# A change to a kernel

A Trainium2 kernel in raw Bass. Each change is traced through the code before it is run; then its result is given, and at the end why.

## The inputs

From the reference program:

~~~python
kernel_name = 'mk_xattn_ffn_d4_seqx_r8_3784f4'
~~~

The reference program's inputs, by name, type and shape:

~~~text
x: float32 [8, 256, 128]
ctx_1024: float32 [8, 512, 128]
fside_BxS2_0: float32 [8, 512]
mask_Bx1xSxS2_ik0: int32 [8, 1, 256, 512]
mask_BxS2_bf1: bool [8, 512]
L0_ffn_router_w: float32 [16, 128]
L0_ffn_router_b: float32 [16]
L0_ffn_w1: float32 [512, 128]
L0_ffn_b1: float32 [512]
L0_ffn_w2: float32 [128, 512]
L0_ffn_b2: float32 [128]
L1_xattn_Wv: float32 [128, 128]
L1_xattn_Wk: float32 [128, 128]
L1_xattn_Wq: float32 [128, 128]
L1_xattn_Wo: float32 [128, 128]
L1_xattn_bo: float32 [128]
L1_ffn_norm1_w: float32 [128]
L1_ffn_w1: float32 [512, 128]
L1_ffn_act_scale: float32 [1]
L1_ffn_act_bias: float32 [1]
L1_ffn_norm2_w: float32 [512]
L1_ffn_w2: float32 [128, 512]
L2_xattn_Wq: float32 [1024, 128]
L2_xattn_Wkv: float32 [2048, 128]
L2_xattn_Wout: float32 [128, 1024]
L2_xattn_b_out: float32 [128]
L2_ffn_wqkv: float32 [2, 128, 1536]
L2_ffn_q_scale: float32 [2, 64]
L2_ffn_k_scale: float32 [2, 64]
L2_ffn_wo: float32 [2, 512, 128]
L2_ffn_ln_g: float32 [2, 128]
L2_ffn_ln_b: float32 [2, 128]
L2_ffn_w1: float32 [2, 128, 682]
L2_ffn_b1: float32 [2, 682]
L2_ffn_w2: float32 [2, 341, 128]
L2_ffn_b2: float32 [2, 128]
L3_xattn_wq: float32 [128, 128]
L3_xattn_bq: float32 [128]
L3_xattn_wk: float32 [128, 128]
L3_xattn_bk: float32 [128]
L3_xattn_wv: float32 [128, 128]
L3_xattn_bv: float32 [128]
L3_xattn_wo: float32 [128, 128]
L3_xattn_bo: float32 [128]
L3_ffn_clip_x: float32 [1]
L3_ffn_clip_down: float32 [1]
L3_ffn_w_gate: float32 [352, 128]
L3_ffn_w_up: float32 [352, 128]
L3_ffn_w_down: float32 [128, 352]
~~~

## The kernel

This version passes the check below. Parts that the changes do not touch are left out, as marked.

~~~python
import numpy as np
import concourse.bass as bass
from concourse import mybir
from contextlib import ExitStack
F32 = mybir.dt.float32
BF16 = mybir.dt.bfloat16
I32 = mybir.dt.int32
U8 = mybir.dt.uint8
ACT = mybir.ActivationFunctionType
ALU = mybir.AluOpType
AX = mybir.AxisListType
P = 128
B = 8
D = 128
S = 256
KV = 512
# ... lines 17 to 26 left out
        self.sem = ctx.enter_context(nc.semaphore(name))
        self.before = 0
# ... lines 29 to 59 left out
class Machine:
    def __init__(self, nc, ctx, dram):
# ... lines 62 to 104 left out
        self.max_spread = sig("max_spread")
# ... lines 106 to 160 left out
        self.step = sig("step")
# ... lines 162 to 166 left out
def sbuf(m, ctx, name, shape, dt=F32):
    return ctx.enter_context(m.nc.sbuf_tensor(name, shape, dt))
def psum(m, ctx, name, shape, dt=F32):
    return ctx.enter_context(m.nc.psum_tensor(name, shape, dt))
CONSTS = [("minus_half", 64), ("ident", P), ("spread4", 4 * P), ("spread2", 8 * P),
          ("ones", P), ("band", 3 * P), ("shift", P), ("last", P),
# ... lines 173 to 213 left out
    def __init__(self, m, ctx, tiles, tag, buffers=2, dummies=0):
# ... lines 215 to 253 left out
def l0_cross_attention(m):
    nc, d, x, k = m.nc, m.dram, m.x, m.consts
    with ExitStack() as ctx:
# ... lines 257 to 266 left out
        ring = Ring([psum(m, ctx, f"ring{n}_l0x", [P, 512]) for n in range(2)], m.filled, m.drained, 0, lead=TURNS)
        first = lambda f: (0, 0, f - ring.lead)
        s_ps = [psum(m, ctx, f"s_ps{j}_l0x", [P, KV]) for j in range(TPB)]
        t_ps = [psum(m, ctx, f"t_ps{j}_l0x", [P, KV]) for j in range(TPB)]
        y_ps = [psum(m, ctx, f"y_ps{u}_l0x", [P, TPB * D]) for u in range(2)]
        with nc.Block() as block:
# ... lines 273 to 287 left out
            def _(dve):
# ... lines 289 to 294 left out
                with dve.Fori(0, PAIRS) as i:
                    for u in range(2):
                        b = 2 * i + u
                        for j in range(TPB):
                            dve.wait_ge(*m.turned.after(TPB * b + j + 1))
                            dve.tensor_copy(pT[j][:].rearrange("p c t -> p (c t)"), t_ps[j][:]).then_inc(m.turned_copied.sem, 1)
# ... lines 301 to 305 left out
                        for j in range(TPB):
                            ins = dve.scalar_tensor_tensor(out=x[:, TPB * b + j, :], in0=y_ps[u][:, j * D:(j + 1) * D],
# ... lines 308 to 332 left out
            def _(pe):
# ... lines 334 to 343 left out
                with pe.Fori(0, PAIRS) as i:
                    for u in range(2):
                        b = 2 * i + u
                        pe.wait_ge(*m.streamed[1 - u].after(32 * (i + u + 1)))
                        for j in range(TPB):
                            pe.wait_ge(*m.probs_ready.after(TPB * b + j + 1))
                            pe.wait_ge(*m.turned_copied.after(TPB * b + j - 1))
                            for c in range(CPB):
                                ins = pe.transpose(t_ps[j][:, c * P:(c + 1) * P], probs[j][:, c * P:(c + 1) * P], k["ident"])
# ... lines 353 to 355 left out
                        for j in range(TPB):
                            pe.wait_ge(*m.turned_copied.after(TPB * b + j + 1))
                            for c in range(CPB):
                                ins = pe.matmul(y_ps[u][:, j * D:(j + 1) * D], pT[j][:, c, :], rows[:, bass.ds(CPB * b + c, 1), :],
# ... lines 360 to 367 left out
def stay_awake(m, pe, out, n):
    k = m.consts
    for i in range(n):
        pe.matmul(out, k["ident_bf"], k["spread4_bf"][:, 0:out.shape[1]], start=(i == 0), stop=(i == n - 1))
# ... lines 372 to 383 left out
def l0_block_ffn(m):
# ... lines 385 to 391 left out
    T, BT = B * S, 512
    STEPS, TS = T // BT, BT // P
    with ExitStack() as ctx:
# ... lines 395 to 405 left out
        yT = [sb(f"yT{u}", [P, BT]) for u in range(2)]
# ... lines 407 to 410 left out
        ring = Ring([psum(m, ctx, f"ring{n}_l0f", [P, BT]) for n in range(4)], m.filled, m.drained, HC // 2, lead=TURNS + 1)
        first = lambda f: (0, 0, f - ring.lead)
        yT_ps = [psum(m, ctx, f"yT_ps{u}_l0f", [P, BT]) for u in range(2)]
        y_ps = [psum(m, ctx, f"y_ps{u}_l0f", [P, BT]) for u in range(2)]
        assert STEPS == PAIRS
        with nc.Block() as block:
# ... lines 417 to 434 left out
            def _(dve):
# ... lines 436 to 458 left out
                with dve.Fori(0, STEPS) as i:
                    for c in range(HC):
                        cols = hT[:, c, bass.ds(i * BT, BT)]
                        dve.wait_ge(*ring.full(i, 0, SPREAD + c))
                        dve.tensor_tensor(cols, ring.bank(0, SPREAD + c)[:], cols, ALU.mult).then_inc(ring.drains(0, SPREAD + c), 1)
                with dve.Fori(0, STEPS // 2) as i:
                    for u in range(2):
                        dve.wait_ge(*m.turned.after(2 * i + u + 1))
                        tiles = x[:, bass.ds(TS * (2 * i + u), TS), :]
                        dve.tensor_tensor(tiles, y_ps[u][:].rearrange("p (t d) -> p t d", d=D), tiles, ALU.add)\
                            .then_inc(m.x_updated.sem, 1)
                dve.wait_ge(*m.x_updated.after(STEPS))
            @block.scalar
            def _(act):
                turn_all(m, None, act, ring, first, None, xnT)
                keys.scalar(act, [t[:] for t in y_ps])
                act.wait_ge(*m.loaded.after(16 * (5 + HC)))
                with act.Fori(0, STEPS) as i:
                    for c in range(HC):
                        act.wait_ge(*ring.full(i, 0, HID + c))
                        act.activation(hT[:, c, bass.ds(i * BT, BT)], ring.bank(0, HID + c)[:], ACT.Relu, bias=b1[:, c:c + 1])\
                            .then_inc(ring.drains(0, HID + c), 1)
                act.wait_ge(*m.zeroed.after(1))
                for w in range(2):
                    act.wait_ge(*ring.full(0, 0, CHOICE + w))
                    act.activation(chosenT[0:NB, w * T // 2:(w + 1) * T // 2], ring.bank(0, CHOICE + w)[0:NB, :].bitcast(BF16), ACT.Copy)\
                        .then_inc(ring.drains(0, CHOICE + w), 1)
                with act.Fori(0, STEPS // 2) as i:
                    for u in range(2):
                        act.wait_ge(*m.pv_done.after(2 * i + u + 1))
# ... lines 489 to 494 stand in the diff
                at = first(LOGIT)
                pe.wait_ge(*ring.free(*at))
                for f in range(TURNS):
                    pe.wait_ge(*ring.empty(*first(f)))
                for j in range(NT):
                    out = ring.bank(*at[1:])[:, j * NB:(j + 1) * NB]
                    ins = pe.matmul(out, xnT[:, j * P:(j + 1) * P], router[:], start=True, stop=True)
                ins.then_inc(ring.fills(*at[1:]), 1)
                with pe.Fori(0, STEPS) as i:
                    for c in range(HC):
                        pe.wait_ge(*ring.free(i, 0, HID + c))
                        pe.matmul(ring.bank(0, HID + c)[:], w1[:, c * P:(c + 1) * P], xnT[:, bass.ds(i * BT, BT)], start=True, stop=True)\
                            .then_inc(ring.fills(0, HID + c), 1)
                pe.wait_ge(*m.mask_ready.after(1))
                for w in range(2):
                    at = (0, 0, CHOICE + w)
                    pe.wait_ge(*ring.free(*at))
                    bank = ring.bank(*at[1:])[:].bitcast(BF16)
                    for j in range(NT // 2):
                        ins = pe.transpose(bank[0:NB, j * P:(j + 1) * P], chosen[:, w * NT // 2 + j, :], k["ident_bf"])
                    ins.then_inc(ring.fills(*at[1:]), 1)
                for w in range(2):
                    pe.wait_ge(*ring.empty(0, 0, CHOICE + w))
                with pe.Fori(0, STEPS) as i:
                    for c in range(HC):
                        pe.wait_ge(*ring.free(i, 0, SPREAD + c))
                        pe.matmul(ring.bank(0, SPREAD + c)[:], k["spread4_bf"][:, c * P:(c + 1) * P], chosenT[:, bass.ds(i * BT, BT)],
                                  start=True, stop=True).then_inc(ring.fills(0, SPREAD + c), 1)
                with pe.Fori(0, STEPS // 2) as i:
                    for u in range(2):
                        for c in range(HC):
                            pe.wait_ge(*ring.empty(2 * i + u, 0, SPREAD + c))
                        for c in range(HC):
                            ins = pe.matmul(yT_ps[u][:], w2[:, c, :], hT[:, c, bass.ds((2 * i + u) * BT, BT)], start=(c == 0),
                                            stop=(c == HC - 1))
                        ins.then_inc(m.pv_done.sem, 1)
                    for u in range(2):
# ... lines 532 to 534 left out
                        for t in range(TS):
                            ins = pe.transpose(y_ps[u][:, t * D:(t + 1) * D], yT[u][:, t * P:(t + 1) * P], k["ident"])
# ... lines 537 to 551 left out
class FirstKeys:
    STACK = [(0, 0, 0), (8, 0, 1), (16, 1, 0), (24, 1, 1), (32, 0, 2), (40, 2, 0)]
    def __init__(self, m, tag, biased):
# ... lines 555 to 565 left out
        self.ones = sb("ones", [3, KV], BF16)
# ... lines 567 to 585 left out
    def move(self, sp):
# ... lines 587 to 590 left out
        for b in range(2):
            if b == 0:
                sp.wait_ge(*self.ones_set)
                for kT in self.kT:
                    for r in (self.ones_row, 64 + self.ones_row):
                        sp.dma_start(kT[r:r + 3, :, :], self.ones[:].unsqueeze(1).to_broadcast([3, HEADS // 2, KV]))\
# ... lines 597 to 624 left out
    def gpsimd(self, pool):
        m = self.m
        pool.memset(self.zero[:], 0.0).then_inc(m.first_keys_zeroed.sem, 1)
        pool.memset(self.ones[:], 1.0).then_inc(m.first_keys_ones.sem, 1)
# ... lines 629 to 645 left out
def pair_attention(m, tag, wq, wk, wv, wo, bo, bq=None, bk=None, bv=None, mask=None, mask_t=None, key_bias=None, follow=None):
    nc, d, x, k = m.nc, m.dram, m.x, m.consts
    HD, PP = D // HEADS, HEADS // 2
    T = B * PP
# ... lines 650 to 676 left out
    with ExitStack() as ctx:
# ... lines 678 to 713 left out
        st_ps = [psum(m, ctx, f"st_ps{n}_{tag}", [P, 2, 512]) for n in range(2)]
        s_ps = [psum(m, ctx, f"s_ps{n}_{tag}", [P, KV]) for n in range(2)]
        pv_ps = psum(m, ctx, f"pv_ps_{tag}", [P, 512])
        misc = psum(m, ctx, f"misc_{tag}", [P, 512])
# ... lines 718 to 733 left out
        with nc.Block() as block:
            @block.sync
            def _(sp):
# ... lines 737 to 764 left out
                def set_ones(n):
                    for w in range(2):
                        if n == 2:
                            sp.dma_start(kT[n][64 * w + R1:64 * w + R2, :, :], first.ones[:].unsqueeze(1).to_broadcast([3, PP, KV]))\
                                .then_inc(m.stack_landed[n].sem, 16)
                        if biased:
                            sp.dma_start(q[n][64 * w + 48:64 * w + 51, :, :], first.ones[:, 0:S].unsqueeze(1).to_broadcast([3, PP, S]))\
# ... lines 772 to 903 left out
            def _(dve):
# ... lines 905 to 954 left out
                if bv is not None:
                    dve.wait_ge(*m.loaded.after(NLOAD))
                    dve.tensor_scalar(bv_all[:], k["ones"], bv_s[:, 0:1], None, ALU.mult).then_inc(m.ready_made.sem, 1)
# ... lines 958 to 1047 left out
            def _(pe):
# ... lines 1049 to 1134 left out
                stay_awake(m, pe, pv_ps[:], 5)
                fill(XT, 0, 0)
                fill(Q, 0, 0)
                if bv is not None:
                    stay_awake(m, pe, pv_ps[:], 6)
                pe.wait_ge(*m.loaded.after(NLOAD))
                pe.wait_ge(*is_drained(Q, 0, 0))
                if bv is None:
                    pe.matmul(misc[:, 0:D], k["ones"][0:1, :], bo_s[:], start=True, stop=True).then_inc(m.bo_turned.sem, 1)
                else:
                    pe.wait_ge(*m.ready_made.after(2))
                    pe.matmul(misc[:, 0:D], k["ones"][0:1, :], bo_s[:], start=True, stop=False)
                    pe.matmul(misc[:, 0:D], bv_all[:], wo_s[:], start=False, stop=True).then_inc(m.bo_turned.sem, 1)
                stay_awake(m, pe, pv_ps[:], 18 if bv is None else 9)
                for t in range(-LEAD, LAST_SLOT + 1):
                    for j in range(2):
                        if -LEAD < t < 0:
                            stay_awake(m, pe, pv_ps[:], 1)
# ... lines 1153 to 1214 left out
class FirstBits:
    EPS_NORM, EPS_Q, QMAX = 1e-8, 1e-5, 127.0
# ... lines 1217 to 1281 left out
    def scales(self, dve, b):
# ... lines 1283 to 1288 left out
        dve.tensor_scalar(am, am, self.EPS_Q, None, ALU.max).then_inc(m.bits_step.sem, 1)
# ... lines 1290 to 1305 left out
class FirstLocal:
# ... lines 1307 to 1325 left out
    def load(self, sp, layer):
        m, d = self.m, self.m.dram
        sp.dma_start(self.wqkv[:], d["L2_ffn_wqkv"][layer]).then_inc(m.local_loaded.sem, 16)
        for w, name in enumerate(("L2_ffn_q_scale", "L2_ffn_k_scale")):
            sp.dma_start(self.scales[:, w, :], d[name][layer].partition_broadcast(P)).then_inc(m.local_loaded.sem, 16)
# ... lines 1331 to 1408 left out
def wide_attention(m):
# ... lines 1410 to 1433 left out
    before = [(XT, 0, 0), (Q, 0, 0)]
# ... lines 1435 to 1439 left out
    with ExitStack() as ctx:
# ... lines 1441 to 1459 left out
        inv_rest, nothing = sb("inv_rest", [P, TPB * HEADS]), sb("nothing", [P, TPB * HEADS])
# ... lines 1461 to 1466 left out
        ring = [psum(m, ctx, f"ring{n}_l2x", [P, 512]) for n in range(RING)]
        s_ps = [psum(m, ctx, f"s_ps{n}_l2x", [P, KV]) for n in range(2)]
        t_ps = [psum(m, ctx, f"t_ps{n}_l2x", [P, KV]) for n in range(2)]
        bank = lambda job: ring[number[job] % RING]
# ... lines 1471 to 1483 left out
        with nc.Block() as block:
# ... lines 1485 to 1533 left out
            def _(dve):
# ... lines 1535 to 1615 left out
                for b in range(B):
                    for s in range(STEPS):
# ... lines 1618 to 1621 left out
                        for c in (2 * s, 2 * s + 1):
# ... lines 1623 to 1626 left out
                            dve.tensor_copy(pT[g % 2][:, hh, :, j * P:(j + 1) * P], t_ps[c % 2][:].rearrange("p (c t) -> p c t", t=P))\
# ... lines 1628 to 1690 left out
            def _(pe):
# ... lines 1692 to 1750 left out
                                                stop=(g == NG - 1))
                    ins.then_inc(fills(job), 1)
                def scores(b, s):
                    if s == 0 and b > 0:
                        for of in queries(b):
                            pe.wait_ge(*empty(of))
                    if (b, s) > (0, 0):
                        pe.wait_ge(*m.max_ready.after(UNITS * b + 2 * s))
                    if (b, s) == (0, 1):
                        for of in between:
                            pe.wait_ge(*empty(of))
                    for n in (2 * s, 2 * s + 1):
                        g, j, hh = unit(n)
                        rows = slice(hd * hh, hd * (hh + 1))
                        pe.matmul(s_ps[n % 2][:], q[b % 2][rows, g, j * P:(j + 1) * P], kT[b % 2][rows, g, :], start=True, stop=True)\
                            .then_inc(m.scores_ready.sem, 1)
                def turn_probs(b, s):
                    pe.wait_ge(*m.probs_ready.after(UNITS * b + 2 * s + 2))
                    for n in (2 * s, 2 * s + 1):
                        if (b, s) > (0, 0):
                            pe.wait_ge(*m.unit_copied[n % 2].after(STEPS * b + s))
# ... lines 1772 to 1777 stand in the diff
                scores(0, 0)
                for job in between:
                    fill(job)
                for b in range(B):
                    for s in range(STEPS):
                        if ahead(b, s)[0] < B:
                            scores(*ahead(b, s))
                        turn_probs(b, s)
                        for job in steps[b, s]:
                            fill(job)
                for job in behind:
                    fill(job)
        for n in range(RING):
            for s in (m.filled[n], m.drained[n]):
                s.before += len(range(n, len(jobs), RING))
        for s, n in ((m.loaded, 16), (m.step, 1), (m.ready_made, 1), (m.mask_landed[0], 16), (m.bias_loaded, 16),
                     (m.row_stats, NT), (m.row_moments, NT), (m.var_eps, 2), (m.row_rstd, 2), (m.normed, NT),
                     (m.streamed[0], 16 * (B // 2 - 1)), (m.streamed[1], 16 * (B // 2)), (m.mask_ready, B),
                     (m.bias_added, B), (m.scores_ready, UNITS * B), (m.max_ready, UNITS * B), (m.probs_ready, UNITS * B), (m.turned, UNITS * B),
                     (m.unit_copied[0], STEPS * B), (m.unit_copied[1], STEPS * B),
                     (m.sums_inverted, B), (m.inv_step, 3 * B), (m.inv_split, B), (m.zeroed, 1), (m.out_stats, NT), (m.out_moments, NT),
# ... lines 1799 to 1805 left out
class FirstQuant:
    I, QMAX = 352, 127.0
    ROWS = [min(P, 352 - c * P) for c in range(-(-352 // P))]
    NC, LAST = len(ROWS), ROWS[-1]
    def __init__(self, m):
        local, NC, I = m.local, self.NC, self.I
# ... lines 1812 to 1837 left out
        m, x, step = self.m, self.m.x, self.m.quant_step
# ... lines 1839 to 1861 left out
        m, w, wd, NC, LAST, QMAX = self.m, self.w, self.wd, self.NC, self.LAST, self.QMAX
        wscale, dscale = self.wscale, self.dscale
        rows = lambda n, c: w[0:self.ROWS[c], n, c, :]
        step = m.quant_step
# ... lines 1866 to 1909 left out
        m, NC = self.m, self.NC
# ... lines 1911 to 1918 left out
def l1_bit_ffn(m):
    nc, d, x, k = m.nc, m.dram, m.x, m.consts
    H = 512
    HC = H // P
    STEPS = 4
    TS = NT // STEPS
    EPS_NORM, EPS_Q, QMAX = FirstBits.EPS_NORM, FirstBits.EPS_Q, FirstBits.QMAX
    pairs, bits = m.first_pairs, m.first_bits
    pairs.extend()
    with ExitStack() as ctx:
        sb = lambda name, shape, dt=F32: sbuf(m, ctx, f"{name}_l1f", shape, dt)
        w, am_x = bits.w, bits.am
        wq = sb("wq", [P, 2, H], BF16)
        n2w = sb("n2w", [P, H])
        gain, offset = sb("gain", [P, 1]), sb("offset", [P, 1])
        wsum, wmean, wscale = sb("wsum", [P, 2]), sb("wmean", [P, 2]), sb("wscale", [P, 2])
        cc_x, ss, ms, rr, am, iv, qs, cc = [sb(name, [P, NT]) for name in ("cc_x", "ss", "ms", "rr", "am", "iv", "qs", "cc")]
        junk = sb("junk", [P, TS, H])
        xqT = sb("xqT", [P, NT * P], BF16)
        h, hr, hq = sb("h", [P, NT, H]), sb("hr", [P, NT, H]), sb("hq", [P, NT, H], BF16)
        hqT = sb("hqT", [P, NT, H], BF16)
# ... lines 1940 to 1946 stand in the diff
        for i in range(STEPS):
            jobs += [("hidden", TS * i + j) for j in range(TS)]
            lo = (VALUES if i < 2 else KEYS)[0] + TS * (i % 2)
            jobs += [("pairs", n) for n in range(lo, lo + TS)]
        number = {job: n for n, job in enumerate(jobs)}
        with nc.Block() as block:
            @block.sync
            def _(sp):
                for dst, src in ((n2w[:], d["L1_ffn_norm2_w"][0, :].partition_broadcast(P)),
                                 (gain[:], d["L1_ffn_act_scale"][0, :].partition_broadcast(P)),
                                 (offset[:], d["L1_ffn_act_bias"][0, :].partition_broadcast(P))):
                    sp.dma_start(dst, src).then_inc(m.loaded.sem, 16)
                pairs.sync(sp)
                sp.wait_ge(*m.first_pairs_loaded.after(48))
                pairs.sync_queries(sp)
                sp.wait_ge(*m.loaded.after(48))
            @block.gpsimd
            def _(pool):
                bits.power(pool, B - 1)
                bits.square_power(pool, B - 1)
                for i in range(STEPS):
# ... lines 1968 to 1971 left out
            def _(dve):
                def quantise_hidden(i):
# ... lines 1974 to 1979 left out
                    dve.tensor_tensor(r, r, n2w[:].unsqueeze(1).to_broadcast([P, TS, H]), ALU.mult).then_inc(m.step.sem, 1)
                    dve.wait_ge(*m.squares_summed.after(TS * (i + 1)))
                    dve.tensor_scalar(small(ms), small(ss), 1.0 / H, EPS_NORM, ALU.mult, ALU.add).then_inc(m.squares_ready.sem, 1)
# ... lines 1983 to 1988 left out
                    dve.tensor_scalar(small(am), small(am), EPS_Q, None, ALU.max).then_inc(m.step.sem, 1)
                    dve.wait_ge(*m.step.after(at + 5))
                    dve.reciprocal(small(iv), small(am)).then_inc(m.step.sem, 1)
                    dve.tensor_scalar(small(cc), small(am), 1.0 / QMAX, wmean[:, 1:2], ALU.mult, ALU.mult).then_inc(m.scales_ready.sem, 1)
                    dve.wait_ge(*m.step.after(at + 6))
                    dve.scalar_tensor_tensor(out=small(qs), in0=small(iv), scalar=QMAX, in1=small(rr), op0=ALU.mult, op1=ALU.mult).then_inc(m.step.sem, 1)
                    dve.wait_ge(*m.step.after(at + 7))
                    for j in range(TS * i, TS * (i + 1)):
                        dve.tensor_scalar(hr[:, j, :], hr[:, j, :], qs[:, j:j + 1], MAGIC, ALU.mult, ALU.add).then_inc(m.step.sem, 1)
                    dve.wait_ge(*m.step.after(at + 7 + TS))
                    dve.tensor_scalar(hq[:, rows, :], r, MAGIC, QMAX, ALU.subtract, ALU.min).then_inc(m.hidden_quantised.sem, 1)
                def add_output(i):
                    dve.wait_ge(*m.pv_done.after(i + 1))
                    dve.wait_ge(*m.scales_ready.after(2 + i + 1))
                    for j in range(TS):
                        t = TS * i + j
                        ins = dve.scalar_tensor_tensor(out=x[:, t, :], in0=y_ps[:, j * D:(j + 1) * D], scalar=cc[:, t:t + 1], in1=x[:, t, :],
                                                       op0=ALU.mult, op1=ALU.add)
                    ins.then_inc(m.x_updated.sem, 1)
                def scale_inputs(lo, hi):
                    dve.tensor_scalar(cc_x[:, lo:hi], am_x[:, lo:hi], 1.0 / QMAX, wmean[:, 0:1], ALU.mult, ALU.mult).then_inc(m.scales_ready.sem, 1)
                dve.tensor_reduce(wsum[:], w, AX.X, ALU.add, apply_absolute_value=True).then_inc(m.ready_made.sem, 1)
                bits.scales(dve, B - 2)
# ... lines 2012 to 2018 stand in the diff
                for n in range(2):
                    dve.tensor_scalar(w[:, n, :], w[:, n, :], wscale[:, n:n + 1], MAGIC, ALU.mult, ALU.add).then_inc(m.step.sem, 1)
                dve.wait_ge(*m.step.after(4))
                dve.tensor_scalar(w, w, MAGIC, 1.0, ALU.subtract, ALU.min).then_inc(m.step.sem, 1)
                dve.wait_ge(*m.step.after(5))
                dve.tensor_scalar(wq[:], w, -1.0, None, ALU.max).then_inc(m.ready_made.sem, 1)
                scale_inputs(0, 2 * TPB * 3)
                bits.round(dve, B - 2)
                for offset_of in (6, 7, 8, 10, 12):
                    bits.vector(dve, B - 1, offset_of)
                bits.scales(dve, B - 1)
                bits.round(dve, B - 1)
                scale_inputs(2 * TPB * 3, NT)
                dve.wait_ge(*m.loaded.after(48))
                quantise_hidden(0)
                for i in range(1, STEPS):
                    quantise_hidden(i)
                    add_output(i - 1)
                add_output(STEPS - 1)
                dve.wait_ge(*m.x_updated.after(STEPS))
            @block.scalar
            def _(act):
                def copy_inputs(f):
                    act.wait_ge(*m.x_turned.after(f + 1))
                    act.activation(xqT[:, f * 512:(f + 1) * 512], t_ps[f % 2][:, 0:256].bitcast(BF16), ACT.Copy).then_inc(m.turned_copied.sem, 1)
# ... lines 2044 to 2070 left out
                def copy_hidden(i):
                    for u in range(2):
                        act.wait_ge(*m.turned.after(2 * i + u + 1))
                        act.activation(hqT[:, TS * i + 2 * u:TS * i + 2 * u + 2, :].rearrange("p t n -> p (t n)"), t_ps[u][:].bitcast(BF16), ACT.Copy)\
# ... lines 2075 to 2092 left out
            def _(pe):
                def turn_inputs(f):
# ... lines 2095 to 2097 left out
                    for j in range(TS):
                        ins = pe.transpose(t_ps[f % 2][:].bitcast(BF16)[:, j * P:(j + 1) * P], bits.xq[:, TS * f + j, :], k["ident_bf"])
# ... lines 2100 to 2115 left out
                        pairs.product(pe, jobs[n][1], ring[n % TS][:]).then_inc(m.filled[n % TS].sem, 1)
                def turn_hidden(i):
                    pe.wait_ge(*m.hidden_quantised.after(i + 1))
                    for u in range(2):
                        pe.wait_ge(*m.turned_copied.after(2 * i + u + 3))
                        for j in range(2):
                            for c in range(HC):
                                ins = pe.transpose(t_ps[u][:].bitcast(BF16)[:, (j * HC + c) * P:(j * HC + c + 1) * P],
                                                   hq[:, TS * i + 2 * u + j, c * P:(c + 1) * P], k["ident_bf"])
                        ins.then_inc(m.turned.sem, 1)
                def output(i):
                    if i:
                        pe.wait_ge(*m.x_updated.after(i))
                    for u in range(2):
                        pe.wait_ge(*m.turned_copied.after(4 + 2 * i + u + 1))
                        for j in range(2):
                            t = 2 * u + j
                            for c in range(HC):
                                ins = pe.matmul(y_ps[:, t * D:(t + 1) * D], hqT[:, TS * i + t, c * P:(c + 1) * P],
                                                wq[:, 1, c * D:(c + 1) * D], start=(c == 0), stop=(c == HC - 1))
                    ins.then_inc(m.pv_done.sem, 1)
# ... lines 2137 to 2160 stand in the diff
        bits.close()
        for s, n in ((m.loaded, 48), (m.ready_made, 2), (m.max_spread, 1), (m.step, SETUP + ROW_STEPS * STEPS),
                     (m.squares_ready, STEPS), (m.powers_ready, STEPS), (m.scales_ready, 2 + STEPS),
                     (m.squares_summed, NT), (m.h_squared, STEPS), (m.hidden_quantised, STEPS), (m.x_turned, 4), (m.turned, 2 * STEPS),
                     (m.turned_copied, 4 + 2 * STEPS), (m.pv_done, STEPS), (m.x_updated, STEPS)):
            s.before += n
        for s in m.filled[0:TS] + m.drained[0:TS]:
            s.before += len(jobs) // TS
def shift_tokens(m, pe, dve, act, ring, first, hb):
    x, k = m.x, m.consts
    half, tiles = D // 2, NT // 2
    if dve is not None:
        dve.tensor_copy(hb[:, :, 0:half], x[:, :, 0:half]).then_inc(m.unshifted.sem, 1)
    for w in range(2):
        at = first(w)
        bank = ring.bank(*at[1:])[:].rearrange("p (t e) -> p t e", e=half)
        if pe is not None:
            pe.wait_ge(*ring.free(*at))
            pe.matmul(bank, k["shift"], x[:, tiles * w:tiles * (w + 1), half:D], start=True, stop=False)
            pe.matmul(bank[:, 1:tiles:2, :], k["last"], x[:, tiles * w:tiles * (w + 1):2, half:D], start=False, stop=True)\
                .then_inc(ring.fills(*at[1:]), 1)
# ... lines 2182 to 2184 left out
def local_attention(m, layer):
# ... lines 2186 to 2212 left out
    with ExitStack() as ctx:
        sb = lambda name, shape, dt=F32: sbuf(m, ctx, f"{name}_l2a{layer}", shape, dt)
# ... lines 2215 to 2225 left out
        inv, inv_rest, nothing = [sb(n, [P, TPB * NH]) for n in ("inv", "inv_rest", "nothing")]
# ... lines 2227 to 2232 left out
        ring = Ring([psum(m, ctx, f"ring{n}_l2a{layer}", [P, 512]) for n in range(RING)], m.filled, m.drained, PER,
# ... lines 2234 to 2236 left out
        s_ps = [psum(m, ctx, f"s_ps{n}_l2a{layer}", [P, 512]) for n in range(DEEP)]
        t_ps = [psum(m, ctx, f"t_ps{n}_l2a{layer}", [P, 512]) for n in range(2)]
# ... lines 2239 to 2252 left out
        with nc.Block() as block:
            @block.sync
            def _(sp):
                sp.dma_start(wo[:], d["L2_ffn_wo"][layer].rearrange("(g p) n -> p g n", p=P)).then_inc(m.loaded.sem, 16)
                if layer == 1:
# ... lines 2258 to 2300 left out
            def _(dve):
# ... lines 2302 to 2357 left out
                def attend(i, u, left=2):
                    b = 2 * i + u
                    at = lambda f: turn(i, u, f)
                    for s in range(STEPS):
# ... lines 2362 to 2367 left out
                        dve.tensor_copy(pT[s % 2][:, 0].rearrange("p c t -> p (c t)"), t_ps[0][:, 0:BAND]).then_inc(m.unit_copied[0].sem, 1)
# ... lines 2369 to 2392 left out
            def _(act):
# ... lines 2394 to 2452 left out
                def attend(i, u, left=2):
                    b = 2 * i + u
                    for s in range(STEPS):
                        act.wait_ge(*ring.full(*group_before(i, u, s)))
                        act.wait_ge(*m.turned.after(NH * b + 2 * s + 2))
                        act.activation(pT[s % 2][:, 1].rearrange("p c t -> p (c t)"), t_ps[1][:, 0:BAND], ACT.Copy).then_inc(m.unit_copied[1].sem, 1)
# ... lines 2459 to 2476 left out
            def _(pe):
# ... lines 2478 to 2522 left out
                                ins = pe.matmul(bank[:, j * D:(j + 1) * D], o[1 - u][:, g, j * P:(j + 1) * P], wo[:, g, :], start=(g == 0),
                                                stop=(g == NG - 1))
                    else:
                        of, g = (1 - u, NG - 1) if f == LAST else (u, f - GROUP)
                        for copied in m.unit_copied:
                            pe.wait_ge(*copied.after(STEPS * b + (0 if f == LAST else g + 1)))
                        pe.wait_ge(*ring.free(*at))
                        for c in range(TPB):
                            for hh in range(2):
                                rows = slice(HD * hh, HD * (hh + 1))
                                vc = v[of][:, c, (2 * g + hh) * HD:(2 * g + hh + 1) * HD]
                                if c == 0:
                                    ins = pe.matmul(bank[rows, 0:S], vc, pT[g % 2][:, hh, 0:2, :].rearrange("p c t -> p (c t)"),
                                                    start=True, stop=False)
                                else:
                                    ins = pe.matmul(bank[rows, P:S], vc, pT[g % 2][:, hh, 2, :], start=False, stop=True)
                    ins.then_inc(ring.fills(*at[1:]), 1)
                def scores(i, u, g):
                    halves = [(s_ps[hh], slice(HD * hh, HD * (hh + 1))) for hh in range(2)]
                    for out, rows in halves:
# ... lines 2543 to 2548 stand in the diff
                    pe.wait_ge(*ring.empty(*prepared(0, f)))
                scores(0, 0, 0)
                for w in range(SHIFTS):
                    at, tiles = shifted(w), of_rest(w)
                    pe.wait_ge(*ring.free(*at))
                    out = ring.bank(*at[1:])[:, 0:REST // 2 * D // 2].rearrange("p (t e) -> p t e", e=D // 2)
                    pe.matmul(out, k["shift"], x[:, tiles, D // 2:D], start=True, stop=False)
                    pe.matmul(out[:, 1:REST // 2:2, :], k["last"], x[:, tiles.start:tiles.stop:2, D // 2:D], start=False, stop=True)\
                        .then_inc(ring.fills(*at[1:]), 1)
                pe.wait_ge(*m.unshifted.after(1))
                for w in range(SHIFTS):
                    pe.wait_ge(*ring.empty(*shifted(w)))
                for f in range(TURNS):
                    at = turned(f)
                    pe.wait_ge(*ring.free(*at))
                    for j in range(4):
                        ins = pe.transpose(ring.bank(*at[1:])[:, j * P:(j + 1) * P], hb[:, 2 * TPB + 4 * f + j, :], k["ident"])
                    ins.then_inc(ring.fills(*at[1:]), 1)
                pe.wait_ge(*m.loaded.after(16))
                pe.wait_ge(*m.zeroed.after(10))
                pe.wait_ge(*m.ready_made.after(2))
                def attend(i, u, left=2):
                    b = 2 * i + u
                    for s in range(STEPS):
# ... lines 2573 to 2579 left out
                        for n in (2 * s, 2 * s + 1):
                            pe.wait_ge(*m.unit_copied[n % 2].after(STEPS * b + s))
                            for c in range(3):
                                ins = pe.transpose(t_ps[n % 2][:, c * P:(c + 1) * P], probs[n % (2 * DEEP)][:, c * P:(c + 1) * P], k["ident"])
# ... lines 2584 to 2602 left out
def gelu_ffn(m, layer, total=None):
    nc, d, x, k = m.nc, m.dram, m.x, m.consts
    keys = m.first_keys if layer == 0 else None
    if keys:
        keys.takes(d["L3_xattn_wk"], d["L3_xattn_bk"], d["time_bias"])
    local = m.local if layer == 0 else None
    HID = int(D * 4 * 2 / 3)
    ROWS = [min(P, HID - c * P) for c in range(-(-HID // P))]
    NC = len(ROWS)
    T, BT = B * S, 512
    NB, TB = T // BT, BT // P
    RING = 4
    half = D // 2
    with ExitStack() as ctx:
        sb = lambda name, shape, dt=F32: sbuf(m, ctx, f"{name}_l2f{layer}", shape, dt)
# ... lines 2618 to 2627 left out
        gate = sb("gate", [P, NC, BT])
        prod = sb("prod", [P, NC, T])
        ring = [psum(m, ctx, f"ring{n}_l2f{layer}", [P, BT]) for n in range(RING)]
        turn_ps = [psum(m, ctx, f"turn_ps{u}_l2f{layer}", [P, BT]) for u in range(2)]
        y_ps = [psum(m, ctx, f"y_ps{u}_l2f{layer}", [P, BT]) for u in range(2)]
# ... lines 2633 to 2641 left out
        bank = lambda n: ring[n % RING]
# ... lines 2643 to 2648 left out
        cols = lambda i: slice(BT * i, BT * (i + 1))
        with nc.Block() as block:
            @block.sync
            def _(sp):
                sp.dma_start(w1[:], d["L2_ffn_w1"][layer]).then_inc(m.loaded.sem, 16)
                for dst, src in ((lg, d["L2_ffn_ln_g"]), (lb, d["L2_ffn_ln_b"])):
                    sp.dma_start(dst[:], src[layer].rearrange("(p o) -> p o", o=1)).then_inc(m.loaded.sem, 16)
                for c, r in enumerate(ROWS):
                    for w in range(2):
                        lo = w * HID + c * P
                        sp.dma_start(b1[0:r, w, c:c + 1], d["L2_ffn_b1"][layer, lo:lo + r].rearrange("(p o) -> p o", o=1))\
                            .then_inc(m.loaded.sem, 16)
                sp.dma_start(b2[:], d["L2_ffn_b2"][layer].partition_broadcast(P)).then_inc(m.bias_loaded.sem, 16)
                for c, r in enumerate(ROWS):
                    sp.dma_start(w2[0:r, c, :], d["L2_ffn_w2"][layer, c * P:c * P + r, :]).then_inc(m.qk_loaded.sem, 16)
# ... lines 2664 to 2678 left out
            def _(dve):
# ... lines 2680 to 2703 left out
                def add_output(i):
                    dve.wait_ge(*m.bias_added.after(i + 1))
                    dve.wait_ge(*m.pv_done.after(i + 1))
                    dve.tensor_tensor(x[:, tiles(i), :], y_ps[i % 2][:].rearrange("p (t d) -> p t d", d=D), x[:, tiles(i), :], ALU.add)\
# ... lines 2708 to 2746 left out
            def _(act):
                def copy_turned(i):
                    act.wait_ge(*m.x_turned.after(i + 1))
                    act.activation(hT[:, cols(i)], turn_ps[i % 2][:], ACT.Identity, bias=lb[:, 0:1], scale=lg[:, 0:1])\
# ... lines 2751 to 2770 left out
                for i in range(NB):
# ... lines 2772 to 2779 left out
                    if keys and i == 0:
                        keys.scalar(act, [t[:] for t in y_ps])
            @block.tensor
            def _(pe):
                def turn(i):
# ... lines 2785 to 2787 left out
                    for j in range(TB):
                        ins = pe.transpose(turn_ps[i % 2][:, j * P:(j + 1) * P], hn[:, TB * i + j, :], k["ident"])
# ... lines 2790 to 2793 left out
                        pe.wait_ge(*m.turned_copied.after(i + 1))
                    for w, lo in ((0, HID), (1, 0)):
                        n = number(i, c, w)
                        pe.wait_ge(*free(n))
                        pe.matmul(bank(n)[0:r, :], w1[:, lo + c * P:lo + c * P + r], hT[:, cols(i)], start=True, stop=True).then_inc(fills(n), 1)
                def output(i):
                    for c in range(NC):
                        pe.wait_ge(*empty(number(i, c, 1)))
                    if i >= 2:
                        pe.wait_ge(*m.x_updated.after(i - 1))
                    if i == 0:
                        pe.wait_ge(*m.qk_loaded.after(16 * NC))
                        if keys:
                            pe.wait_ge(*m.first_keys_copied.after(2))
                    for t in range(TB):
                        for c, r in enumerate(ROWS):
                            ins = pe.matmul(y_ps[i % 2][:, t * D:(t + 1) * D], prod[0:r, c, (TB * i + t) * P:(TB * i + t + 1) * P], w2[0:r, c, :],
                                            start=(c == 0), stop=(c == NC - 1))
                    ins.then_inc(m.pv_done.sem, 1)
                for i in range(NB):
# ... lines 2814 to 2819 stand in the diff
                    for n in behind.get((i, c), ()):
                        at = index[LOCAL, n]
                        if n == local.SHIFT:
                            pe.wait_ge(*m.x_updated.after(1))
                        pe.wait_ge(*free(at))
                        local.fill(pe, n, bank(at), empty_local).then_inc(fills(at), 1)
                for i in range(NB):
                    hidden(i, 0)
                    fill_local(i, 0)
                    hidden(i, 1)
                    fill_local(i, 1)
                    if i + 1 < NB:
                        turn(i + 1)
                    hidden(i, 2)
                    fill_local(i, 2)
                    if keys and i == 0:
                        keys.tensor(pe, [t[:] for t in y_ps])
# ... lines 2837 to 2842 stand in the diff
            local.close()
        for n in range(RING):
            for s in (m.filled[n], m.drained[n]):
                s.before += len(range(n, len(jobs), RING))
        for s, n in ((m.loaded, 16 * (3 + 2 * NC)), (m.bias_loaded, 16), (m.qk_loaded, 16 * NC), (m.unshifted, NB), (m.row_stats, NT),
                     (m.row_moments, NT), (m.var_eps, NB), (m.row_rstd, NB), (m.normed, NT), (m.x_turned, NB), (m.turned_copied, NB),
                     (m.bias_added, NB), (m.pv_done, NB), (m.x_updated, NB), (m.step, NB if total is not None else 0)):
            s.before += n
def l2_local_transformer(m):
    x = m.x
    m.first_keys = FirstKeys(m, "l3x", biased=True)
    m.x, m.y_padded = m.local.y, m.local.y_padded
    for layer in range(2):
        local_attention(m, layer)
        gelu_ffn(m, layer, total=x if layer == 1 else None)
    m.x = x
def l3_quantised_ffn(m):
    nc, d, x, k = m.nc, m.dram, m.x, m.consts
    quant = m.first_quant
    I, ROWS, NC, LAST, QMAX = quant.I, quant.ROWS, quant.NC, quant.LAST, quant.QMAX
    T, BT = B * S, 512
    NB, TB = T // BT, BT // P
    with ExitStack() as ctx:
# ... lines 2866 to 2873 left out
        gate = [sb(f"gate{c}", [P, BT]) for c in range(NC)]
        hT, hq = sb("hT", [P, NB, NC, BT]), sb("hq", [P, NB, NC, BT], BF16)
        part = [sb(f"part{u}", [P, TB, D]) for u in range(2)]
        g_ps = [psum(m, ctx, f"g_ps{c}_l3f", [P, BT]) for c in range(NC)]
        u_ps = [psum(m, ctx, f"u_ps{c}_l3f", [P, BT]) for c in range(NC)]
        y_ps = [psum(m, ctx, f"y_ps{u}_l3f", [P, BT]) for u in range(2)]
        w_bank, wd_bank, d_bank, max_banks = g_ps[0], g_ps[1], g_ps[2], (y_ps[1], y_ps[0])
        SCALED = 10
        with nc.Block() as block:
# ... lines 2883 to 2891 left out
            def _(dve):
                def find_scale(n, src, at):
# ... lines 2894 to 2896 left out
                    dve.wait_ge(*m.max_spread.after(n + 1))
# ... lines 2898 to 2912 left out
                def hidden(n):
                    for c, r in enumerate(ROWS):
                        dve.wait_ge(*m.gate_ready.after(NC * n + c + 1))
                        dve.scalar_tensor_tensor(out=hT[0:r, n, c, :], in0=u_ps[c][0:r, :], scalar=hscale[0:r, 1, c:c + 1],
# ... lines 2917 to 2926 left out
                def add_output(n):
# ... lines 2928 to 2931 left out
                    dve.tensor_tensor(part[u][:], y_ps[u][:].rearrange("p (t d) -> p t d", d=D),
# ... lines 2933 to 2959 left out
            def _(act):
                act.activation(sig[:], quant.clips, ACT.Sigmoid).then_inc(m.act_step.sem, 1)
                act.activation(hT[LAST:P, :, NC - 1, :], k["ones"][LAST:P, 0:1].unsqueeze(1).to_broadcast([P - LAST, NB, BT]), ACT.Copy, scale=0.0)\
# ... lines 2963 to 2973 left out
                def copy_turned(n):
                    act.wait_ge(*m.x_turned.after(n + 1))
                    act.activation(xqT[:, n * BT:(n + 1) * BT], y_ps[n % 2][:, 0:BT // 2].bitcast(BF16), ACT.Copy)\
# ... lines 2977 to 2994 left out
            def _(pe):
                bank = w_bank[:, 0:I].bitcast(BF16)
                for n in range(2):
                    for c, r in enumerate(ROWS):
                        ins = pe.transpose(bank[:, n * I + c * P:n * I + c * P + r], quant.wq[0:r, n, c, :], k["ident_bf"][0:r, 0:r])
                ins.then_inc(m.turned.sem, 1)
                bank = wd_bank[:, 0:NC * D // 2].bitcast(BF16)
                for c, r in enumerate(ROWS):
                    ins = pe.transpose(bank[0:r, c * D:(c + 1) * D], quant.wdq[:, c * P:c * P + r], k["ident_bf"])
                ins.then_inc(m.turned.sem, 1)
                def spread_max(n):
                    pe.wait_ge(*m.row_max.after(n + 1))
                    pe.transpose(max_banks[n][0:1, 0:P], top[:, n:n + 1], k["ident"]).then_inc(m.max_turned.sem, 1)
                    pe.wait_ge(*m.max_found.after(n + 1))
                    pe.matmul(max_banks[n][:, P:P + 1], k["ones"][0:1, :], peak[0:1, n:n + 1], start=True, stop=True)\
                        .then_inc(m.max_spread.sem, 1)
                def turn(n):
                    pe.wait_ge(*m.x_quantised.after(n + 1))
                    if n >= 2:
                        pe.wait_ge(*m.turned_copied.after(3 + n - 1))
                    bank = y_ps[n % 2][:, 0:BT // 2].bitcast(BF16)
                    for j in range(TB):
# ... lines 3017 to 3022 stand in the diff
                    pe.wait_ge(*m.turned_copied.after(3 + n + 1))
                    for c, r in enumerate(ROWS):
                        if n:
                            pe.wait_ge(*m.hidden_ready.after(NC * (n - 1) + c + 1))
                        cols = slice(n * BT, (n + 1) * BT)
                        pe.matmul(g_ps[c][0:r, :], wT[:, 0, c * P:c * P + r], xqT[:, cols], start=True, stop=True)
# ... lines 3029 to 3039 stand in the diff
                    if n >= 2:
                        pe.wait_ge(*m.pv_copied.after(n - 1))
                    for t in range(TB):
                        for c, r in enumerate(ROWS):
                            ins = pe.matmul(y_ps[u][:, t * D:(t + 1) * D], hq[0:r, n, c, t * P:(t + 1) * P],
                                            wdT[0:r, c, :], start=(c == 0), stop=(c == NC - 1))
                    ins.then_inc(m.pv_done.sem, 1)
        for s, n in ((m.loaded, 16 * NB), (m.step, SCALED + 3), (m.act_step, 2), (m.zeroed, 1), (m.turned, 2), (m.turned_copied, 3 + NB),
                     (m.row_max, 2), (m.max_turned, 2), (m.max_found, 2), (m.max_spread, 2), (m.x_quantised, NB),
                     (m.x_turned, NB), (m.scales_ready, 1), (m.scores_ready, NC * NB), (m.gate_ready, NC * NB), (m.hidden_ready, NC * NB),
                     (m.hidden_clipped, 2 * NB), (m.hidden_rounded, NB), (m.hidden_quantised, NB), (m.pv_done, NB), (m.pv_copied, NB),
                     (m.x_updated, NB)):
            s.before += n
    m.local.held.close()
    m.first_pairs.held.close()
PHASES = [l0_cross_attention, convert_constants, l0_block_ffn, l1_cross_attention, l1_bit_ffn, wide_attention,
          l2_local_transformer, l3_cross_attention, l3_quantised_ffn]
def program(nc, dram, out):
    with ExitStack() as ctx:
        m = Machine(nc, ctx, dram)
        load_constants(m, ctx)
# ... lines 3061 to 3063 left out
def shape_constants():
# ... lines 3065 to 3067 left out
    c["ones"] = np.ones((P, P), f)
# ... lines 3069 to 3090 left out
    sign = np.concatenate([-np.ones(32, f), np.ones(32, f)])
# ... lines 3092 to 3106 left out
    ctx = np.concatenate([i["ctx_1024"], np.zeros((AHEAD, KV, D), np.float32)]).reshape(-1, D)
# ... lines 3108 to 3141 left out
~~~

## The check

Each version is built for the chip and then run in the instruction-level simulator with its race detector on. The run must end, and the outputs must be finite and agree with the reference within bounds. A version can fail by a data race, a semaphore race, a deadlock, NaN or inf, wrong values, a read of memory that it has not written, or a refusal by the build. The simulator fills memory that was never written with NaN and refuses most reads of bytes that still belong to an earlier tile.

## Change 1, to the kernel above

~~~diff
--- before.py
+++ after.py
@@ -489,6 +489,7 @@
                         act.activation(yT[u][:], yT_ps[u][:], ACT.Identity, bias=b2[:, 0:1]).then_inc(m.pv_copied.sem, 1)
             @block.tensor
             def _(pe):
+                stay_awake(m, pe, y_ps[1][:], 11)
                 turn_all(m, pe, None, ring, first, norm.xn[0], None)
                 keys.tensor(pe, [t[:] for t in y_ps])
                 pe.wait_ge(*m.loaded.after(16 * (5 + HC)))
@@ -1772,6 +1773,7 @@
                         for c in range(CPB):
                             ins = pe.transpose(t_ps[n % 2][:, c * P:(c + 1) * P], probs[n % 4][:, c * P:(c + 1) * P], k["ident"])
                         ins.then_inc(m.turned.sem, 1)
+                stay_awake(m, pe, t_ps[1][:], 5)
                 for job in before:
                     fill(job)
                 pe.wait_ge(*empty((Q, 0, 0)))
@@ -1940,7 +1942,7 @@
         ring = [psum(m, ctx, f"ring{j}_l1f", [P, H]) for j in range(TS)]
         t_ps = [psum(m, ctx, f"t_ps{j}_l1f", [P, 512]) for j in range(2)]
         y_ps = psum(m, ctx, "y_ps_l1f", [P, TS * D])
-        w_ps = psum(m, ctx, "w_ps_l1f", [P, 2])
+        w_ps = psum(m, ctx, "w_ps_l1f", [P, 512])
         SETUP, ROW_STEPS = 5, 7 + TS
         VALUES, KEYS = (pairs.JOBS // 2, pairs.JOBS), (0, pairs.JOBS // 2)
         jobs = []
@@ -2012,7 +2014,7 @@
                 for offset_of in (0, 1, 2, 3):
                     bits.vector(dve, B - 1, offset_of)
                 dve.wait_ge(*m.max_spread.after(1))
-                dve.tensor_scalar(wmean[:], w_ps[:], 1.0 / (H * D), EPS_Q, ALU.mult, ALU.max).then_inc(m.step.sem, 1)
+                dve.tensor_scalar(wmean[:], w_ps[:, 0:2], 1.0 / (H * D), EPS_Q, ALU.mult, ALU.max).then_inc(m.step.sem, 1)
                 dve.wait_ge(*m.step.after(1))
                 dve.reciprocal(wscale[:], wmean[:]).then_inc(m.step.sem, 1)
                 dve.wait_ge(*m.step.after(2))
@@ -2137,24 +2139,29 @@
                 turn_inputs(0)
                 turn_inputs(1)
                 pe.wait_ge(*m.ready_made.after(1))
-                pe.matmul(w_ps[:], k["ones"], wsum[:], start=True, stop=True).then_inc(m.max_spread.sem, 1)
+                pe.matmul(w_ps[:, 0:2], k["ones"], wsum[:], start=True, stop=True).then_inc(m.max_spread.sem, 1)
+                idle = w_ps[:, 128:512]
+                stay_awake(m, pe, y_ps[:], 7)
                 pe.wait_ge(*m.ready_made.after(2))
                 hidden(0)
                 project_pairs(0)
                 turn_inputs(2)
                 turn_inputs(3)
                 hidden(1)
+                stay_awake(m, pe, idle, 16)
                 turn_hidden(0)
                 project_pairs(1)
                 hidden(2)
                 output(0)
                 turn_hidden(1)
                 project_pairs(2)
+                stay_awake(m, pe, idle, 10)
                 hidden(3)
                 output(1)
                 turn_hidden(2)
                 project_pairs(3)
                 output(2)
+                stay_awake(m, pe, idle, 16)
                 turn_hidden(3)
                 output(3)
         pairs.close()
@@ -2543,6 +2550,7 @@
                         pe.matmul(out[:, 0:P], q[u][rows, g, 0:P], kT[u][rows, g, 0:P], start=True, stop=True)
                     for out, rows in halves:
                         pe.matmul(out[:, TILES[1]], q[u][rows, g, P:S], kT[u][rows, g, 64:S], start=True, stop=True).then_inc(m.scores_ready.sem, 1)
+                stay_awake(m, pe, t_ps[0][:], 6 * layer)
                 for b, f in AHEAD_OF_LOOP:
                     fill(-1, 1, f, prepared(b, f), prepares=b)
                 for f in range(TURN, V):
@@ -2814,6 +2822,7 @@
                     out = bank(i)[:, 0:TB * half].rearrange("p (t e) -> p t e", e=half)
                     pe.matmul(out, k["shift"], x[:, tiles(i), half:D], start=True, stop=False)
                     pe.matmul(out[:, 1:TB:2, :], k["last"], x[:, TB * i:TB * (i + 1):2, half:D], start=False, stop=True).then_inc(fills(i), 1)
+                stay_awake(m, pe, y_ps[1][:], 8)
                 turn(0)
                 pe.wait_ge(*m.loaded.after(16 * (3 + 2 * NC)))
                 def fill_local(i, c):
@@ -2837,6 +2846,7 @@
                     if i > 0:
                         output(i - 1)
                 output(NB - 1)
+                stay_awake(m, pe, turn_ps[0][:], 8)
         if keys:
             keys.close()
         if local:
@@ -3017,6 +3027,7 @@
                         ins = pe.transpose(bank[:, j * P:(j + 1) * P], xq[:, TB * n + j, :], k["ident_bf"])
                     ins.then_inc(m.x_turned.sem, 1)
                 spread_max(0)
+                stay_awake(m, pe, u_ps[NC - 1][:], 4)
                 turn(0)
                 turn(1)
                 for n in range(NB):
@@ -3029,11 +3040,15 @@
                         pe.matmul(u_ps[c][0:r, :], wT[:, 1, c * P:c * P + r], xqT[:, cols], start=True, stop=True)\
                             .then_inc(m.scores_ready.sem, 1)
                     if n + 2 < NB:
+                        stay_awake(m, pe, y_ps[n % 2][:, BT // 2:BT], 12)
                         turn(n + 2)
+                stay_awake(m, pe, y_ps[0][:, BT // 2:BT], 14)
                 pe.wait_ge(*m.hidden_ready.after(NC * NB))
                 pe.matmul(d_bank[:, 0:D], k["ones"], quant.diag, start=True, stop=True)
                 pe.wait_ge(*m.turned_copied.after(3 + NB))
+                stay_awake(m, pe, y_ps[1][:, BT // 2:BT], 10)
                 spread_max(1)
+                stay_awake(m, pe, y_ps[1][:, BT // 2:BT], 20)
                 for n in range(NB):
                     u = n % 2
                     pe.wait_ge(*m.hidden_quantised.after(n + 1))
~~~

### Trace

1. The hunks, in order.
- H1 `l0_block_ffn`, PE: 11 dummy matmuls into `y_ps[1][:]` before `turn_all`.
- H2 `wide_attention`, PE: 5 into `t_ps[1][:]` at the block start.
- H3 to H5 `l1_bit_ffn`: `w_ps` grows from [P, 2] to [P, 512]; its matmul and its DVE read become `w_ps[:, 0:2]`; 7 dummies into `y_ps[:]`; 16, 10, 16 into `idle = w_ps[:, 128:512]`.
- H6 `local_attention`: `6 * layer` into `t_ps[0][:]`.
- H7, H8 `gelu_ffn`: 8 into `y_ps[1][:]` before `turn(0)`; 8 into `turn_ps[0][:]` after `output(NB - 1)`.
- H9, H10 `l3_quantised_ffn`: 4 into `u_ps[NC - 1][:]`; 12 into `y_ps[n % 2][:, 256:512]` in the loop; 14 into `y_ps[0][:, 256:512]`; 10 and 20 into `y_ps[1][:, 256:512]` around `spread_max(1)`.

2. Legality of the dummies. `stay_awake` issues `pe.matmul(out, k["ident_bf"], k["spread4_bf"][:, 0:out.shape[1]], ...)` with no wait and no increment. Widths are 512, 384 and 256 fp32 columns, each inside one 2 KiB bank; `spread4` has 4 * P = 512 columns. All 128 partitions are written. `convert_constants` precedes `l0_block_ffn` in `PHASES`, so both bf16 operands exist. With n = 0 (layer 0, H6) nothing is issued. No semaphore count moves.

3. PSUM space in `l1_bit_ffn`. STEPS = 4 and `y_ps` = TS * D columns; T = 2048 gives NT = 16, TS = 4. Banks: ring 4, `t_ps` 2, `y_ps` 1, `w_ps` now 512 * 4 = 2048 bytes, 1 bank. Total 8 * 2048 = 16384 bytes, exactly the 16 KiB of a partition. It fits.

4. The rule to test. The Trainium skill, PSUM — Partial Sum Buffer, states that a TensorE write and a ScalarE or VectorE access on one bank and quadrant collide even at disjoint columns, and that matmuls complete in program order. Each dummy group therefore needs every other engine's access to its bank ordered by a semaphore, before or after.

5. H1, H2, H6. Each group stands at the head of its PE block. Later readers of those banks wait on increments of later PE instructions: `dve.wait_ge(*m.turned.after(...))` in H1, `m.turned` after the transposes into `t_ps` in H2 and H6. The bodies of `keys.scalar` and the `t_ps` waits in `wide_attention` are left out. Later writers are transposes or `start=True` groups, which overwrite. Nothing printed conflicts.

6. H5. Does `idle` overlap the DVE read of `w_ps[:, 0:2]` in time? DVE: wait `m.max_spread.after(1)`, read with `m.step` +1, wait `m.step.after(1)`, ..., then the `wq` op increments `m.ready_made` to 2. PE passes `pe.wait_ge(*m.ready_made.after(2))` before `hidden(0)`, and the first `idle` group follows `hidden(1)`. `w_ps` is never read again. The 7 into `y_ps[:]` precede `output(0)`, whose `start=(c == 0)` groups overwrite, and `add_output` waits on `m.pv_done`. Closed by `m.ready_made.after(2)`.

7. H7, H8. `y_ps[1]` is written before `turn(0)`; its readers are `keys.scalar` and `add_output`, behind later PE work. For `turn_ps[0]`, NB = 4: ACT reads it in `copy_turned(0)` and `copy_turned(2)`. `hidden` holds `pe.wait_ge(*m.turned_copied.after(i + 1))` under a condition that is left out; `hidden(3, c)` needs `hT` from `copy_turned(3)`, so value 4 is passed before `output(3)`. The final group is clear.

8. H9. NC = 3, `u_ps[2]` is none of `w_bank`, `wd_bank`, `d_bank` (`g_ps[0..2]`) or `max_banks`. DVE first reads it in `hidden(0)` after `m.gate_ready`; the real matmul has `start=True`. No earlier reader is printed.

9. H10, loop groups. `copy_turned(n)` reads `y_ps[n % 2][:, 0:256]` on ACT. Trip n opens with `pe.wait_ge(*m.turned_copied.after(3 + n + 1))`.
- n = 0: waits for 4, copy 0 done; dummies into `y_ps[0]`; ACT may be reading `y_ps[1]`, another bank; `turn(2)` follows.
- n = 1: waits for 5; dummies into `y_ps[1]`; ACT may be reading `y_ps[0]` for copy 2.
- n = 2, 3: waits for 6, 7; no dummies.
The DVE read of `max_banks[0]` = `y_ps[1]` at column 128 feeds the scale behind `m.x_quantised`, which `turn(0)` waits on. After the loop the value 7 is passed, so the groups of 14 (`y_ps[0]`) and 10 (`y_ps[1]`) follow all four copies. The 14 are followed by `spread_max(1)` waits before any read of `y_ps[0]`.

10. H10, the 20 after `spread_max(1)`. The indices cross: `max_banks = (y_ps[1], y_ps[0])`, so `max_banks[1]` is `y_ps[0]`. The transpose to `[0:1, 0:P]` and the matmul to `[:, P:P + 1]` land in `y_ps[0]`, and `find_scale` reads the column `[:, P:P + 1]` there after `m.max_spread.after(2)`. The dummies write `y_ps[1]`, a different bank. Does anything read `y_ps[1]` then? Copy 3 is done by `m.turned_copied.after(3 + NB)`. `add_output(1)` reads it only after the output group of n = 1, issued behind the dummies, with `m.pv_done` attached to its last matmul. That group restarts each tile with `start=(c == 0)`, so columns 256:512 are overwritten. This one is clean.

11. H9 again: what runs on `y_ps[1]` between `spread_max(0)` and `turn(1)`? The new group there targets `u_ps[2]`, not the max bank. The n = 1 group lands on `y_ps[1][:, 256:512]` after `turn(1)` and its copy; column 128 was already overwritten by `turn(1)` in the kernel as it stood, so the scale was consumed earlier.

12. Written-bits. Each dummy group's `start=True` clears bits over its bank. Is any accumulation open in that bank? The groups sit between whole `start`/`stop` groups in every hunk. In `y_ps[n % 2]` the bf16 transposes never accumulate. Values are finite: at most 20 sums of constants. No dummy result is read before being overwritten.

13. Block ends. H8's last group carries no increment, and the end of `nc.Block()` follows it, whose handling is not printed. In layer 0 the next phase's PE work follows in matmul order, and other engines reach PSUM only behind PE increments. In `wide_attention`, `local_attention` and `l0_block_ffn` the head groups reuse banks from the earlier phase, which the same block boundary separates; the existing `stay_awake(m, pe, pv_ps[:], 5)` depends on it too, but the boundary itself is unseen.

14. Weighing. No count, wait or value path changes, and PSUM fits at exactly 8 banks. Every dummy group falls in a window where the printed waits keep ACT and DVE off its bank. The riskiest new accesses are the 20 matmuls after `spread_max(1)`, closed by `max_banks = (y_ps[1], y_ps[0])` together with `pe.wait_ge(*m.turned_copied.after(3 + NB))`, and the `idle` writes, closed by `m.ready_made.after(2)`. The residual risk is a bank conflict in lines left out. The forecast is a pass.

Verdict before the run: it passes the check (chance of passing: 82 in 100).

### Result

The version passed the check.

## Why change 1 passed

A near version failed with a data race:

~~~text
PsumBankConflict: PSUM bank conflict (core 0): DVE READ(w_ps_l1f) and the earlier PE WRITE(w_ps_l1f) both use PSUM bank 7, partitions 0-31, and nothing orders them: the earlier instruction is PE instruction #2067 and engine DVE is only synchronized with PE instructions through #2058.
Prior Instruction I-6340 :  PE Matmult out=[dt.float32@w_ps_l1f_set+128:[[512, 128], [1, 384]]] in=[dt.bfloat16@consts_bf_set+128:[[1664, 128], [1, 384]], dt.bfloat16@consts_bf_set:[[1664, 128], [1, 128]]] start_tensor_calc=False stop_tensor_calc=True tile_size=(128, 128) tile_position=(0, 0) 
[cut]
~~~

From that version to this one:

~~~diff
--- before.py
+++ after.py
@@ -2142,5 +2142,5 @@
                 pe.matmul(w_ps[:, 0:2], k["ones"], wsum[:], start=True, stop=True).then_inc(m.max_spread.sem, 1)
                 idle = w_ps[:, 128:512]
-                stay_awake(m, pe, idle, 9)
+                stay_awake(m, pe, y_ps[:], 7)
                 pe.wait_ge(*m.ready_made.after(2))
                 hidden(0)
~~~

The change adds dummy PE writes to PSUM, so it holds only if no ACT or DVE access meets them unordered. The deciding rule is in the Trainium skill, PSUM — Partial Sum Buffer: a TensorE write and a VectorE read on one bank and quadrant collide even at disjoint columns. The message applies the same rule.

The tightest place is `w_ps` in `l1_bit_ffn`, now one bank holding both `w_ps[:, 0:2]` and `idle`. DVE reads `w_ps[:, 0:2]` after `m.max_spread.after(1)`, which orders it behind PE work only up to the `wsum` matmul. The near version issued `stay_awake(m, pe, idle, 9)` directly behind that matmul. The message names the pair: DVE is synchronized with PE through #2058, and #2067, nine instructions later, is I-6340, the group's last matmul, writing 384 columns from offset 128 in bank 7.

This version sends that group to `y_ps[:]`, another bank, which DVE reads only after `m.pv_done`. The `idle` groups of 16, 10 and 16 stand behind `pe.wait_ge(*m.ready_made.after(2))`. That value comes from the `wq` op, which DVE issues after `dve.wait_ge(*m.step.after(1))` on the `wmean` read. Chip behaviour: not run.

The trace in hindsight. Step 6 decided it, closing `idle` with `m.ready_made.after(2)` and placing the 7 dummies in `y_ps`; the near version's conflict shows that this window is real. Step 14 overstates one point: the printed waits do not close every window, since the groups at block heads rest on the unprinted block boundary, and the wait before the `y_ps` read in `add_output` of `l3_quantised_ffn`, which step 10 uses, is left out. The 8 banks (4 + 2 + 1 + 1) and the crossing of `max_banks[1]` to `y_ps[0]` recount correctly. Steps 5, 7 and 13 rested on left-out lines: `keys.scalar`, the condition above the `m.turned_copied` wait in `hidden`, and the block end. Step 9 inferred the link from `find_scale` to `m.x_quantised`, and steps 2 and 3 inferred the `spread4_bf` width and NT = 16. The pass settles these for the simulator only.

To carry over. When dummy matmuls are added to keep PE busy, find for each target bank the last ACT or DVE access before the group and the first after it, and name the semaphore that orders each. Unused columns of a bank that is being read give no protection.
